# Four-layer Mamba scan with channel gating, followed by three attention layers

A Trainium2 kernel in Tile, and a series of changes to it. Each change is traced through the code, then its result is given.

The Mamba phase walks 64 units (4 layers, 8 images, 2 chunks of 512 tokens), each of 16 scan steps over two channel pairs and eight state groups. In a step, TensorE forms the inputs in PSUM (`forced`), ScalarE the decays, `product` multiplies the states by `ct` on GpSimd (on VectorE in the last two steps), and three steps later `summed` transposes and adds them into `y`; `leave` and `gate` bring `y` back and multiply it into `sz`. Beside the steps, the generators `weights`, `inward`, `onward`, `turn` and `outward` advance at the positions 0 to 63 listed in `BESIDE_SCAN`, each for a unit at its own offset. `InOrder` keeps TensorE, VectorE, ScalarE and GpSimd in program order, nearly all DMAs go through the unwrapped `nc.sync`, and Tile orders accesses and hands out the slots of each tag. The attention phase then runs on the spilled activations.

## The inputs

The reference program's inputs, by name, type and shape:

~~~text
x: float32 [8, 256, 32, 32]
L0_conv_ln_w: float32 [4, 256]
L0_conv_ln_b: float32 [4, 256]
L0_conv_in_proj_w: float32 [4, 1024, 256]
L0_conv_conv_w: float32 [4, 512, 4]
L0_conv_conv_b: float32 [4, 512]
L0_conv_x_proj_w: float32 [4, 48, 512]
L0_conv_dt_proj_w: float32 [4, 512, 16]
L0_conv_dt_proj_b: float32 [4, 512]
L0_conv_A_log: float32 [4, 512, 16]
L0_conv_D: float32 [4, 512]
L0_conv_out_proj_w: float32 [4, 256, 512]
L0_conv_se_w1: float32 [64, 256]
L0_conv_se_b1: float32 [64]
L0_conv_se_w2: float32 [256, 64]
L0_conv_se_b2: float32 [256]
L0_conv_bn_w: float32 [256]
L0_conv_bn_b: float32 [256]
L1_conv_w_proj: float32 [256, 768]
L1_conv_b_proj: float32 [768]
L1_conv_w_out: float32 [256, 256]
L1_conv_b_out: float32 [256]
L2_conv_Wq: float32 [256, 256]
L2_conv_bq: float32 [256]
L2_conv_Wk: float32 [256, 256]
L2_conv_bk: float32 [256]
L2_conv_Wv: float32 [256, 256]
L2_conv_bv: float32 [256]
L2_conv_gamma: float32 [1]
L3_conv_Wq: float32 [256, 256]
L3_conv_bq: float32 [256]
L3_conv_Wk: float32 [256, 256]
L3_conv_bk: float32 [256]
L3_conv_Wv: float32 [256, 256]
L3_conv_bv: float32 [256]
L3_conv_Wo: float32 [256, 256]
L3_conv_bo: float32 [256]
~~~

## The kernel

This version passes the check below. Parts that the changes do not touch are left out, as marked.

~~~python
import math
from contextlib import ExitStack
from itertools import chain
import numpy as np
import concourse.bass as bass
import concourse.tile as tile
from concourse import mybir
from concourse._compat import with_exitstack
from concourse.masks import make_identity
F32 = mybir.dt.float32
AF = mybir.ActivationFunctionType
ALU = mybir.AluOpType
AX = mybir.AxisListType
PSUM = bass.MemoryType.PSUM
DRAM = bass.MemoryType.DRAM
P = 128
B, C, HW = 8, 256, 1024
CT = C // P
T = 512
NCH = HW // T
NL, DI, DS, DTR, K = 4, 512, 16, 16, 4
DT = DI // P
NG = 2
TT = HW // P
H = P // 2
NB = T // P
NGR = DS // NG
X_B, X_C, XP = 32, 96, 112
V_CW, V_CB, V_DB, V_AL, V_D, V_LW, V_LB, V_N = 0, 16, 20, 24, 88, 92, 94, 96
G_SEB2, G_BNW, G_BNB, G_BQ1, G_BK1, G_BO1, G_BQ2, G_BK2, G_BQ3, G_BK3, G_BO3, G_N = range(0, 24, 2)
class InOrder:
    def __init__(self, tc, engine):
        self.tc, self.engine = tc, engine
    def __getattr__(self, name):
        def call(*args, **kwargs):
            return self.tc.keep_in_program_order(getattr(self.engine, name)(*args, **kwargs))
        return call
class Engines:
    def __init__(self, tc):
        nc = tc.nc
        self.tensor, self.vector, self.scalar, self.gpsimd = (InOrder(tc, e) for e in (nc.tensor, nc.vector, nc.scalar, nc.gpsimd))
        self.sync = nc.sync
LAG_Y = 3
PARTS = ("ct", "a", "bx0", "da0", "y", "z", "bx1", "da1", "b", "hc", "c", "d", "g")
BESIDE_SCAN = (
    ("weights", 2, (0, 0, 0, 11)),
    ("onward", 1, (1, 8, 8, 8, 8, 13, 19, 25, 27, 31, 35, 35, 41, 45, 46, 51)),
    ("turn", 1, (46, 49, 57, 58)),
    ("outward", -1, (6, 13, 16, 20, 23, 30, 32, 33, 35, 41, 48, 50, 53, 53, 57)),
    ("inward", 2, (0, 0, 3, 10, 15, 19, 19, 29, 29, 34, 39, 39, 44, 44, 44, 46, 49, 59, 63)),
)
DIAGONALS = (12, 24, 36, 39, 44, 48, 52, 56)
LAST_ON_VECTOR = (2, 1)
PROLOGUE = "WIIWIZZZWIWWIIIIIIIIIIIIIIIJOJOJOGJOJJOGJOOOJOOJJJTGCOGOJOGCGOJJOOTJDGJJJGTJT"
def mamba_phase(tc, ctx, a, spill, ident, gvec, stats):
    nc = Engines(tc)
    cst = ctx.enter_context(tc.tile_pool(name="m_cst", bufs=1))
    wp = ctx.enter_context(tc.tile_pool(name="m_w", bufs=1))
    wk1 = ctx.enter_context(tc.tile_pool(name="m_wk1", bufs=1))
    wk2 = ctx.enter_context(tc.tile_pool(name="m_wk2", bufs=2))
    wk5 = ctx.enter_context(tc.tile_pool(name="m_wk5", bufs=5))
    wk3 = ctx.enter_context(tc.tile_pool(name="m_wk3", bufs=3))
    dgp = ctx.enter_context(tc.tile_pool(name="m_dg", bufs=NGR + 2))
    dap = ctx.enter_context(tc.tile_pool(name="m_da", bufs=8))
    drp = ctx.enter_context(tc.tile_pool(name="m_dr", bufs=3, space=DRAM))
    dr1 = ctx.enter_context(tc.tile_pool(name="m_dr1", bufs=1, space=DRAM))
    ps_b = ctx.enter_context(tc.tile_pool(name="m_psb", bufs=2, space=PSUM))
    ps_y = ctx.enter_context(tc.tile_pool(name="m_psy", bufs=1, space=PSUM))
    ps_m = ctx.enter_context(tc.tile_pool(name="m_psm", bufs=2, space=PSUM))
    mean_w = cst.tile([P, P], F32, name="mean_w")
    nc.gpsimd.memset(mean_w, 1.0 / C)
    eps = cst.tile([P, 1], F32, name="eps")
    nc.gpsimd.memset(eps, 1e-5)
    twin = cst.tile([P, H], F32, name="twin")
    for r in range(2):
        nc.vector.tensor_copy(twin[r * H:(r + 1) * H, :], ident[r * H:(r + 1) * H, r * H:(r + 1) * H])
    HALF = H * NB * H * NG
    diagonals = [dr1.tile([(NGR + 1) * 2 * HALF], F32, name=f"diagonals{k}") for k in range(2)]
    zero = wk1.tile([P, CT, T], F32, name="zero", tag="res")[:, 0, :]
    nc.gpsimd.memset(zero, 0.0)
    se1 = cst.tile([P, CT, 64], F32, name="se1")
    se2 = cst.tile([64, C], F32, name="se2")
    seb1 = cst.tile([64, 1], F32, name="seb1")
    seb2 = cst.tile([P, CT], F32, name="seb2")
    def clear():
        for d in diagonals:
            for g in range(NGR + 1):
                nc.sync.dma_start(d[g * 2 * HALF:(g + 1) * 2 * HALF].rearrange("(p r) -> p r", p=P), zero)
            yield
        nc.sync.dma_start(se1, a["se_w1"])
        nc.sync.dma_start(se2, a["se_w2"])
        nc.sync.dma_start(seb1, a["se_b1"])
        nc.scalar.activation(seb2, gvec[:, G_SEB2:G_SEB2 + CT], AF.Identity, scale=-1.0)
    def weights(s):
        l = s["l"]
# ... lines 96 to 98 left out
        v = w["vec"] = wp.tile([P, V_N], F32, name=f"vec{l}", tag="vec", bufs=2)
        nc.sync.dma_start(v, a["m_vec"][l])
        w["in"] = wp.tile([P, CT, 2 * DI], F32, name=f"win{l}", tag="win")
        nc.sync.dma_start(w["in"], a["m_in"][l])
        yield
        w["A"] = wp.tile([P, DT * DS], F32, name=f"A{l}", tag="A", bufs=2)
        nc.scalar.activation(w["A"], v[:, V_AL:V_AL + DT * DS], AF.Exp)
        nc.scalar.activation(w["A"], w["A"], AF.Identity, scale=-1.0)
        yield
        w["dd"] = wp.tile([P, DT, H], F32, name=f"dd{l}", tag="dd", bufs=2)
        for j in range(DT):
            nc.gpsimd.tensor_scalar_mul(w["dd"][:, j, :], twin, v[:, V_D + j:V_D + j + 1])
        yield
        ps = ps_m.tile([P, T], F32, name=f"pib{l}", tag="mm")
# ... lines 113 to 116 left out
        w["ib"] = wp.tile([P, 2 * DT], F32, name=f"ib{l}", tag="ib")
        nc.scalar.copy(w["ib"], ps[:, :2 * DT])
        w["nb"] = wp.tile([P, DT], F32, name=f"nb{l}", tag="nb")
        nc.scalar.activation(w["nb"], w["ib"][:, :DT], AF.Identity, scale=-1.0)
        w["head"] = wp.tile([P, DT, K - 1], F32, name=f"head{l}", tag="head")
        w["cb"] = wp.tile([P, DT], F32, name=f"cb{l}", tag="cb")
        taps = v[:, V_CW:V_CW + DT * K].rearrange("p (j k) -> p k j", k=K)
        nc.gpsimd.tensor_tensor(w["head"][:, :, K - 2], taps[:, 0, :], w["nb"], ALU.mult)
        for k in range(1, K):
            nc.gpsimd.tensor_tensor(w["cb"], taps[:, 0, :] if k == 1 else w["cb"], taps[:, k, :], ALU.add)
            if k < K - 1:
                nc.gpsimd.tensor_tensor(w["head"][:, :, K - 2 - k], w["cb"], w["nb"], ALU.mult)
        nc.gpsimd.tensor_tensor(w["cb"], w["cb"], w["ib"][:, :DT], ALU.mult)
        nc.gpsimd.tensor_tensor(w["cb"], w["cb"], v[:, V_CB:V_CB + DT], ALU.add)
        yield
        for k in range(CT):
            nc.scalar.activation(w["in"][:, k, :], w["in"][:, k, :], AF.Identity, scale=v[:, V_LW + k:V_LW + k + 1])
    def x_weights(l, w):
        w["x"] = wp.tile([P, DT, XP], F32, name=f"wx{l}", tag="wx")
        nc.sync.dma_start(w["x"], a["m_x"][l])
    def dt_weights(l, w):
        w["dt"] = wp.tile([H + DTR, DI], F32, name=f"wdt{l}", tag="wdt")
        for r in range(2):
            nc.sync.dma_start(w["dt"][r * H:r * H + DTR, :], a["m_dt"][l])
    def out_weights(l, w):
        w["out"] = wp.tile([P, DT, C], F32, name=f"wo{l}", tag="wo")
        nc.sync.dma_start(w["out"], a["m_out"][l])
    def exp_ln_table():
        nc.scalar.preload_act_table_set("natural_log_exp_and_others")
    def tokens(t):
        return t.rearrange("p (b h t) -> p h b t", h=2, b=NB)
    def halves(t):
        return t.rearrange("p (h b t) -> p h b t", h=2, b=NB)
    def inward(s):
# ... lines 151 to 156 left out
        pmu = ps_m.tile([P, T], F32, name=f"pmu{u}", tag="mm")
        for k in range(CT):
            nc.tensor.matmul(pmu, lhsT=mean_w, rhs=x[:, k, :], start=(k == 0), stop=(k == CT - 1))
        xn = wk1.tile([P, CT, T], F32, name=f"xn{u}", tag="xn")
        nc.vector.tensor_tensor(xn, x, pmu.unsqueeze(1).to_broadcast([P, CT, T]), ALU.subtract)
        yield
        sq = wk1.tile([P, CT, T], F32, name=f"sq{u}", tag="sq")
        nc.scalar.activation(sq, xn, AF.Square)
        yield
        pvar = ps_m.tile([P, T], F32, name=f"pvar{u}", tag="mm")
        for k in range(CT):
            nc.tensor.matmul(pvar, lhsT=mean_w, rhs=sq[:, k, :], start=(k == 0), stop=(k == CT - 1))
        nc.scalar.activation(pvar, pvar, AF.Ln, bias=eps)
        nc.scalar.activation(pvar, pvar, AF.Exp, scale=-0.5)
        yield
        nc.vector.tensor_tensor(xn, xn, pvar.unsqueeze(1).to_broadcast([P, CT, T]), ALU.mult)
        yield
        def in_proj(e):
            ps = ps_m.tile([P, T], F32, name=f"pin{u}_{e}", tag="mm")
            for k in range(CT):
                nc.tensor.matmul(ps, lhsT=w["in"][:, k, e * P:(e + 1) * P], rhs=xn[:, k, :],
                                 start=(k == 0), stop=(k == CT - 1))
            return ps
        taps = w["vec"][:, V_CW:V_CW + DT * K].rearrange("p (j k) -> p j k", k=K)
        if c == 0:
            tail = st["tail"] = wk2.tile([P, DT, K - 1], F32, name=f"tail{u}", tag="tail")
            head = w["head"]
        else:
            tail = st["tail"]
            head = wk1.tile([P, DT, K - 1], F32, name=f"head{u}", tag="head")
            more = wk1.tile([P, DT, K - 1], F32, name=f"more{u}", tag="more")
            nc.gpsimd.tensor_tensor(head, tail, taps[:, :, 0:1].to_broadcast([P, DT, K - 1]), ALU.mult)
            for k in range(1, K - 1):
                n = K - 1 - k
                nc.gpsimd.tensor_tensor(more[:, :, :n], tail[:, :, k:], taps[:, :, k:k + 1].to_broadcast([P, DT, n]), ALU.mult)
                nc.gpsimd.tensor_tensor(head[:, :, :n], head[:, :, :n], more[:, :, :n], ALU.add)
        xin = s["xin"] = []
        for q in range(DT // 2):
            xin.append(wk5.tile([P, 2, T], F32, name=f"xin{u}_{q}", tag="xin"))
            for i in range(2):
                j = 2 * q + i
                ps = in_proj(j)
                nc.scalar.activation(xin[q][:, i, :], ps, AF.Identity, scale=taps[:, j, K - 1:K], bias=w["cb"][:, j:j + 1])
                if c == 0:
                    nc.scalar.copy(tail[:, j, :], ps[:, T - K + 1:])
                yield
                for k in range(K - 1):
                    n = K - 1 - k
                    nc.vector.scalar_tensor_tensor(xin[q][:, i, n:], ps[:, :T - n], taps[:, j, k:k + 1], xin[q][:, i, n:], ALU.mult, ALU.add)
                yield
            nc.gpsimd.tensor_tensor(xin[q][:, :, :K - 1], xin[q][:, :, :K - 1], head[:, 2 * q:2 * q + 2, :], ALU.add)
        sz = s["sz"] = wk3.tile([P, DT, T], F32, name=f"sz{u}", tag="sz")
        for e in range(DT):
            ps = in_proj(DT + e)
            nc.scalar.activation(sz[:, e, :], ps, AF.Identity, bias=w["ib"][:, DT + e:DT + e + 1])
            yield
        for q in range(DT // 2):
            nc.scalar.activation(xin[q], xin[q], AF.Silu)
        nc.scalar.activation(sz, sz, AF.Silu)
        exp_ln_table()
        yield
        pp = ps_m.tile([P, T], F32, name=f"pp{u}", tag="mm")
        for i in range(DT):
            nc.tensor.matmul(pp[:XP, :], lhsT=w["x"][:, i, :], rhs=xin[i // 2][:, i % 2, :], start=(i == 0), stop=(i == DT - 1))
        proj = s["proj"] = wk1.tile([XP, T], F32, name=f"proj{u}", tag="proj")
        nc.scalar.copy(tokens(proj), halves(pp[:XP, :]))
        cd = s["cd"] = drp.tile([DS, T], F32, name=f"cdr{u}", tag="cdr")
# ... lines 224 to 226 left out
    def onward(s):
# ... lines 228 to 230 left out
        def col(i):
            return w["vec"][:, i:i + 1]
        pb = ps_m.tile([P, NB, DS], F32, name=f"pb{u}", tag="mm")
        for k in range(NB):
            nc.tensor.transpose(pb[:, k, :], proj[X_B:X_B + DS, k * P:(k + 1) * P], ident[X_B:X_B + DS, X_B:X_B + DS])
        bt = s["bt"] = wk1.tile([P, NB, DS], F32, name=f"bt{u}", tag="bt")
        nc.scalar.copy(bt, pb)
        scatter(s)
        yield
        s["dt"], s["dtx"], s["dtxT"], s["dg"] = [], [], [], []
        for q in range(DT // 2):
            dt = wk3.tile([P, 2, T], F32, name=f"dt{u}_{q}", tag="dt")
            s["dt"].append(dt)
            e = wk1.tile([P, 2, T], F32, name=f"e{u}_{q}", tag="e")
            pds = [ps_m.tile([P, T], F32, name=f"pd{u}_{q}_{r}", tag="mm") for r in range(2)]
            for r in range(2):
                i = 2 * q + r
                nc.tensor.matmul(pds[r], lhsT=w["dt"][r * H:r * H + DTR, i * P:(i + 1) * P], rhs=tokens(proj[r * H:r * H + DTR, :]),
                                 start=True, stop=True)
            for r in range(2):
                nc.scalar.activation(e[:, r, :], pds[r], AF.Abs, bias=col(V_DB + 2 * q + r))
                nc.scalar.activation(dt[:, r, :], pds[r], AF.Relu, bias=col(V_DB + 2 * q + r))
            yield
            nc.scalar.activation(e, e, AF.Exp, scale=-1.0)
            one = wk1.tile([P, 2, T], F32, name=f"one{u}_{q}", tag="one")
            nc.scalar.activation(one, e, AF.Identity, bias=1.0)
            yield
            ln = wk1.tile([P, 2, T], F32, name=f"ln{u}_{q}", tag="sq")
            nc.scalar.activation(ln, one, AF.Ln)
            nc.scalar.activation(one, one, AF.Identity, scale=-1.0, bias=1.0)
            yield
            nc.gpsimd.tensor_tensor(e, e, one, ALU.add)
            yield
            nc.gpsimd.tensor_tensor(e, e, ln, ALU.add)
            yield
            nc.gpsimd.tensor_tensor(dt, dt, e, ALU.add)
            yield
            dtx = wk1.tile([P, 2, T], F32, name=f"dtx{u}_{q}", tag="dtx")
            for i in range(2):
                nc.gpsimd.tensor_tensor(tokens(dtx[:, i, :]), halves(dt[:, i, :]), halves(xin[q][:, i, :]), ALU.mult)
            s["dtx"].append(dtx)
            yield
    def turn(s):
        u = s["name"]
        for q in range(DT // 2):
            dtxT = wk3.tile([P, 2, NB, P], F32, name=f"dtxT{u}_{q}", tag="dtxT")
            s["dtxT"].append(dtxT)
            for i in range(2):
                pt = ps_m.tile([P, NB, P], F32, name=f"pt{u}_{q}_{i}", tag="mm")
                for k in range(NB):
                    nc.tensor.transpose(pt[:, k, :], s["dtx"][q][:, i, k * P:(k + 1) * P], ident)
                nc.scalar.copy(dtxT[:, i, :, :], pt)
                yield
    def scatter(s):
        d = s["dgd"] = diagonals[s["n"] % len(diagonals)]
        for h in range(2):
            for k in range(NB):
                at = h * HALF + k * H * NG
                to = d[at:at + NGR * 2 * HALF].rearrange("(g r) -> g r", g=NGR)[:, :H * (NB * H * NG + NG)]
                to = to.rearrange("g (p r) -> p g r", p=H)[:, :, :NG]
                nc.sync.dma_start(to, s["bt"][h * H:(h + 1) * H, k, :].rearrange("p (g j) -> p g j", j=NG))
    def diagonal(s):
        g = len(s["dg"])
        dg = dgp.tile([P, NB, H, NG], F32, name=f"dg{s['name']}_{g}", tag="dg")
        nc.sync.dma_start(dg, s["dgd"][g * 2 * HALF:(g + 1) * 2 * HALF].rearrange("(p b t j) -> p b t j", p=P, b=NB, t=H))
        s["dg"].append(dg)
    def load_x(s, what):
        x = wk2.tile([P, CT, T], F32, name=f"{what}{s['name']}", tag="x")
        b, c = s["b"], s["c"]
        src = a["x"][b].rearrange("(k p) t -> p k t", p=P)[:, :, c * T:(c + 1) * T] if s["l"] == 0 else spill[b][c]
        nc.sync.dma_start(x, src)
        return x
    def outward(s):
# ... lines 304 to 307 left out
        def project(m, q):
            if q == 0:
                po[m] = ps_m.tile([P, T], F32, name=f"po{u}_{m}", tag="mm")
            for i in range(2 * q, 2 * q + 2):
                nc.tensor.matmul(po[m], lhsT=w["out"][:, i, m * P:(m + 1) * P], rhs=s["sz"][:, i, :],
                                 start=(i == 0), stop=(i == DT - 1))
# ... lines 314 to 332 left out
        def load_gated(h):
            y = ys[h] = x if h == c else wk2.tile([P, CT, T], F32, name=f"sx{b}_{h}", tag="x")
            if h != c:
                nc.sync.dma_start(y, spill[b][h])
            r = rs[h] = wk1.tile([P, CT, T], F32, name=f"res{b}_{h}", tag="xn" if last and h == c else "res")
            nc.sync.dma_start(r, a["x"][b].rearrange("(k p) t -> p k t", p=P)[:, :, h * T:(h + 1) * T])
            return y, r
# ... lines 340 to 342 left out
        if c == 0:
            st["sm"] = wk2.tile([P, NCH, CT], F32, name=f"sm{b}", tag="sm")
# ... lines 345 to 348 left out
        p1 = ps_m.tile([P, T], F32, name=f"se1_{b}", tag="mm")
# ... lines 350 to 352 left out
        g1 = wk2.tile([64, 1], F32, name=f"g1_{b}", tag="g1")
        nc.scalar.activation(g1, p1[:64, 0:1], AF.Relu, scale=1.0 / HW, bias=seb1)
        yield
        p2 = ps_m.tile([P, T], F32, name=f"se2_{b}", tag="mm")
        for m in range(CT):
            nc.tensor.matmul(p2[:, m:m + 1], lhsT=se2[:, m * P:(m + 1) * P], rhs=g1, start=True, stop=True)
        g2 = wk2.tile([P, CT], F32, name=f"g2_{b}", tag="g2")
# ... lines 360 to 382 left out
    def gated(b, h, g2, y, r):
        yield
        for m in range(CT):
            nc.scalar.activation(y[:, m, :], y[:, m, :], AF.Identity, scale=g2[:, m:m + 1])
        yield
        nc.gpsimd.tensor_tensor(y, y, r, ALU.add)
# ... lines 389 to 393 left out
    def forced(s, q, g, i):
        bx = ps_b.tile([P, T, NG], F32, name=f"bx{s['name']}_{q}_{g}_{i}", tag="bx")
        for k in range(NB):
            for h in range(2):
                t = h * (T // 2) + k * H
                nc.tensor.matmul(bx[:, t:t + H, :], lhsT=s["dtxT"][q][h * H:(h + 1) * H, i, k, :], rhs=s["dg"][g][h * H:(h + 1) * H, k, :, :],
                                 start=True, stop=True)
        return bx
    def decays(s, q, g, i):
        das = []
        for j in range(NG):
            da = dap.tile([P, T], F32, name=f"da{s['name']}_{q}_{g}_{i}_{j}", tag="da")
            nn = (2 * q + i) * DS + NG * g + j
            nc.scalar.activation(da, s["dt"][q][:, i, :], AF.Exp, scale=s["w"]["A"][:, nn:nn + 1])
            das.append(da)
        return das
    def summed(s, q, g, j, h):
        if g == 0 and j == 0:
            s["y"] = [ps_y.tile([P, NB, 2, H], F32, name=f"y{s['name']}_{q}_{r}", tag=f"y{r}") for r in range(2)]
            for k in range(NB):
                for i in range(2):
                    for r in range(2):
                        nc.tensor.matmul(s["y"][r][:, k, i, :], lhsT=s["xin"][q][r * H:(r + 1) * H, i, k * P:(k + 1) * P],
                                         rhs=s["w"]["dd"][r * H:(r + 1) * H, 2 * q + i, :],
                                         start=(k == 0 and i == 0), stop=False, skip_group_check=True)
        last = g == NGR - 1 and j == NG - 1
        for k in range(NB):
            for i in range(2):
                for r in range(2):
                    nc.tensor.matmul(s["y"][r][:, k, i, :], lhsT=h[r * H:(r + 1) * H, i, j, k * P:(k + 1) * P], rhs=twin[r * H:(r + 1) * H, :],
                                     is_transpose=True, start=False, stop=(last and k == NB - 1 and i == 1), skip_group_check=True)
    def leave(s, q):
        s["yt"] = wk1.tile([P, 2, NB, P], F32, name=f"yt{s['name']}_{q}", tag="res")
        for r in range(2):
            nc.scalar.copy(s["yt"][:, r, :, :].rearrange("p b t -> p (b t)"), s["y"][r].rearrange("p b i t -> p (b i t)"))
    def gate(s, q):
        for r in range(2):
            z = s["sz"][:, 2 * q + r, :]
            back = ps_y.tile([P, NB, P], F32, name=f"back{s['name']}_{q}_{r}", tag=f"y{r}")
            for k in range(NB):
                nc.tensor.transpose(back[:, k, :], s["yt"][:, r, k, :], ident)
            nc.vector.tensor_tensor(z, back.rearrange("p b t -> p (b t)"), z, ALU.mult)
    units = []
    for l in range(NL):
        for b in range(B):
            st = {}
            for c in range(NCH):
                units.append({"l": l, "b": b, "c": c, "st": st, "n": len(units), "name": f"{l}_{b}_{c}", "last": (b, c) == (B - 1, NCH - 1)})
    steps = [(s, q, g) for s in units for q in range(DT // 2) for g in range(NGR)]
    per_unit = len(steps) // len(units)
    das, cts, hs = {}, {}, {}
    def broadcast(i):
        s, q, g = steps[i]
        ct = cts[i] = wk3.tile([P, NG, T], F32, name=f"ct{s['name']}_{q}_{g}", tag="ct")
        nc.sync.dma_start(ct, s["cd"][NG * g:NG * (g + 1), :].partition_broadcast(P))
    def decay(i, k):
        das[i, k] = decays(*steps[i], k)
    def state(i, k, bx):
        s, q, g = steps[i]
        if k == 0:
            hs[i] = wk3.tile([P, 2, NG, T], F32, name=f"h{s['name']}_{q}_{g}", tag="h", bufs=4)
        c, st = s["c"], s["st"]
        if c == 0 and "h" not in st:
            st["h"] = wk2.tile([P, DT // 2, NGR, 2, NG], F32, name=f"hc{s['name']}", tag="hc")
# ... lines 458 to 460 left out
    def product(i):
        s, q, g = steps[i]
        h = hs[i]
        if s["c"] < NCH - 1:
            nc.vector.tensor_reduce(s["st"]["h"][:, q, g, :, :], h[:, :, :, T - 1:T], AX.X, ALU.add)
        multiply = nc.vector.tensor_tensor if len(steps) - i in LAST_ON_VECTOR else nc.gpsimd.tensor_tensor
        multiply(h, h, cts.pop(i).unsqueeze(1).to_broadcast([P, 2, NG, T]), ALU.mult)
# ... lines 468 to 503 left out
    for i in range(len(steps) + per_unit):
        if i == len(steps) - 2:
            early["outward"] = outward(units[-1])
            for _ in range(2):
                next(early["outward"])
        n, at = divmod(i, per_unit)
        for part in PARTS:
            if part in "abcd":
                beside(n, 4 * at + "abcd".index(part))
            elif part == "ct":
                if 0 <= i + 2 < len(steps):
                    broadcast(i + 2)
            elif part[:2] == "da":
                if 0 <= i + 1 < len(steps):
                    decay(i + 1, int(part[2]))
            elif part[:2] == "bx":
                if 0 <= i < len(steps):
                    k = int(part[2])
                    state(i, k, forced(*steps[i], k))
            elif part == "hc":
                if 0 <= i < len(steps):
                    product(i)
            elif 0 <= i - LAG_Y < len(steps):
                s, q, g = steps[i - LAG_Y]
                if part == "y":
                    for j in range(NG):
                        summed(s, q, g, j, hs[i - LAG_Y])
                    del hs[i - LAG_Y]
                elif g == NGR - 1:
                    (leave if part == "z" else gate)(s, q)
ATT_W = ("wq1", "wk1", "wv1", "wo1", "wq2", "wk2", "wv2", "wq3", "wk3", "wv3", "wo3")
def bn_scale(nc, cst, gvec, stats):
    eps = cst.tile([P, 1], F32, name="eps2")
    nc.gpsimd.memset(eps, 1e-5)
    mv = cst.tile([P, CT, 2], F32, name="mv")
    bsc = cst.tile([P, CT], F32, name="bsc")
    for m in range(CT):
        nc.vector.bn_aggr(mv[:, m, :], stats[:, m, :])
    nc.scalar.activation(bsc, mv[:, :, 1], AF.Ln, bias=eps)
    nc.scalar.activation(bsc, bsc, AF.Exp, scale=-0.5)
    nc.vector.tensor_tensor(bsc, bsc, gvec[:, G_BNW:G_BNW + CT], ALU.mult)
    return mv, bsc
LAG = {1: 1, 2: 1}
PARTS_H = {
# ... lines 548 to 550 left out
BESIDE_H = {
# ... lines 552 to 575 left out
def attention_phase(tc, ctx, a, spill, ident, gvec, stats, out, top):
    nc = Engines(tc)
    cst = ctx.enter_context(tc.tile_pool(name="f_cst", bufs=1))
    xp = ctx.enter_context(tc.tile_pool(name="f_x", bufs=4))
    qp = ctx.enter_context(tc.tile_pool(name="f_q", bufs=3))
    kp = ctx.enter_context(tc.tile_pool(name="f_k", bufs=2))
    pp = ctx.enter_context(tc.tile_pool(name="f_p", bufs=10))
    zp = ctx.enter_context(tc.tile_pool(name="f_z", bufs=3))
    sp = ctx.enter_context(tc.tile_pool(name="f_s", bufs=2))
    ps_s = ctx.enter_context(tc.tile_pool(name="f_pss", bufs=2, space=PSUM))
    ps_o = ctx.enter_context(tc.tile_pool(name="f_pso", bufs=4, space=PSUM))
    def load(name, shape, src):
        t = cst.tile(shape, F32, name=name)
        nc.sync.dma_start(t, src)
        return t
    xs = {}
    def load_x(b):
        x = xs[b] = xp.tile([P, CT, HW], F32, name=f"fx{b}", tag="x")
        for h in range(NCH):
            nc.sync.dma_start(x[:, :, h * T:(h + 1) * T], spill[b][h])
# ... lines 596 to 598 left out
    ones = cst.tile([P, P], F32, name="ones")
    nc.gpsimd.memset(ones, 1.0)
    least = cst.tile([P, T], F32, name="least")
    nc.gpsimd.memset(least, 1.0)
    most = cst.tile([P, T], F32, name="most")
    nc.gpsimd.memset(most, 1.0)
    shift = cst.tile([P, 1], F32, name="shift")
    nc.gpsimd.memset(shift, -40.0)
    mv, bsc = bn_scale(nc, cst, gvec, stats)
    nmu = cst.tile([P, CT], F32, name="nmu")
    nc.scalar.activation(nmu, mv[:, :, 0], AF.Identity, scale=-1.0)
    def gcol(i):
        return gvec[:, i:i + 1]
    def extremes(z):
        nc.vector.tensor_tensor(least, z, least, ALU.min)
        nc.vector.tensor_tensor(most, z, most, ALU.max)
    def project(name, wt, m, x, half):
        ps = ps_o.tile([P, T], F32, name=name, tag="o")
        for k in range(CT):
            nc.tensor.matmul(ps, lhsT=wt[:, k, m * P:(m + 1) * P], rhs=x[:, k, half * T:(half + 1) * T],
                             start=(k == 0), stop=(k == CT - 1))
        return ps
    def qkv(n, b, x, bq, bk, s):
        u = f"{n}_{b}"
        q = s["q"] = qp.tile([P, CT, HW], F32, name=f"fq{u}", tag="q")
        k = s["k"] = kp.tile([P, CT, HW], F32, name=f"fk{u}", tag="k") if bk is not None else None
        v = s["v"] = qp.tile([P, TT, C], F32, name=f"fv{u}", tag="v")
        for m in range(CT):
# ... lines 627 to 635 left out
            for t in range(0, TT, 2):
                ps = ps_o.tile([P, 2, C], F32, name=f"fwv{u}_{t}", tag="o")
# ... lines 638 to 643 left out
    def heads(n, b, s, D, scale):
# ... lines 645 to 649 left out
        def weights(i):
            m, half, kt = steps[i]
            scs = [ps_s.tile([P, 2, T], F32, name=f"fs{u}_{i}_{j}", tag="s") for j in range(pairs)]
# ... lines 653 to 657 left out
            for j in range(pairs):
                p = pp.tile([P, 2, T], F32, name=f"fp{u}_{i}_{j}", tag="p")
                nc.scalar.activation(p, scs[j], AF.Exp, scale=scale)
                ps.append(p)
        def product(i):
            m, half, kt = steps[i]
            if kt == 0:
                acc[m, half] = ps_o.tile([P, T], F32, name=f"fo{u}_{m}_{half}", tag="o")
            if kt == 1:
                acc[m, half, "z"] = [zp.tile([P, 2, T], F32, name=f"fz{u}_{m}_{half}_{j}", tag="z") for j in range(pairs)]
            ps = probs[i]
            for h in range(2 * pairs):
                r = h * D
                nc.tensor.matmul(acc[m, half][r:r + D, :], lhsT=v[:, kt, m * P + r:m * P + r + D], rhs=ps[h // 2][:, h % 2, :],
                                 start=(kt == 0), stop=(kt == TT - 1))
            if kt:
                for j in range(pairs):
                    add = nc.gpsimd.tensor_tensor if j else nc.vector.tensor_tensor
                    add(acc[m, half, "z"][j], acc[m, half, "z"][j] if kt > 1 else probs[i - 1][j], ps[j], ALU.add)
                del probs[i - 1]
            if kt == TT - 1:
                del probs[i]
                summed.append((m, half))
        def divide(m, half):
            z = ps_o.tile([P, T], F32, name=f"fzs{u}_{m}_{half}", tag="o")
            for h in range(2 * pairs):
                r = h * D
                nc.tensor.matmul(z[r:r + D, :], lhsT=ones[:, :D], rhs=acc[m, half, "z"][h // 2][:, h % 2, :], start=True, stop=True)
            rec = sp.tile([P, T], F32, name=f"frec{u}_{m}_{half}", tag="rec")
            nc.vector.reciprocal(rec, z)
            nc.vector.tensor_tensor(q[:, m, half * T:(half + 1) * T], acc.pop((m, half)), rec, ALU.mult)
            extremes(z)
# ... lines 690 to 704 left out
    def residual(b, x, s):
        for m in range(CT):
            for half in range(2):
                sl = slice(half * T, (half + 1) * T)
                ps = project(f"fpo1_{b}_{m}_{half}", w["wo1"], m, s["q"], half)
                nc.vector.scalar_tensor_tensor(x[:, m, sl], ps, gcol(G_BO1 + m), x[:, m, sl], ALU.add, ALU.add)
                yield
    def output(b, s):
        for m in range(CT):
            for half in range(2):
                sl = slice(half * T, (half + 1) * T)
                ps = project(f"fpo3_{b}_{m}_{half}", w["wo3"], m, s["q"], half)
                y = sp.tile([P, T], F32, name=f"fy3_{b}_{m}_{half}", tag="y")
                nc.vector.tensor_scalar(y, ps, gcol(G_BO3 + m), None, ALU.add)
                nc.sync.dma_start(out[b, m * P:(m + 1) * P, sl], y)
                yield
    def layer2(b, x):
# ... lines 722 to 726 left out
        def weights(half, a):
            sc = ps_s.tile([P, 2, T], F32, name=f"fs2{b}_{half}_{a}", tag="s")
# ... lines 729 to 733 left out
            p = probs[half, a] = pp.tile([P, 2, T], F32, name=f"fp2{b}_{half}_{a}", tag="p")
            nc.scalar.activation(p, sc, AF.Exp, bias=shift, scale=-1.0)
            yield
        def product(half, a):
            if a == 0:
                acc["o"] = [ps_o.tile([P, T], F32, name=f"fo2{b}_{half}_{m}", tag="o") for m in range(CT)]
            p = probs[half, a]
            for m in range(CT):
                for j in range(2):
                    nc.tensor.matmul(acc["o"][m], lhsT=v[:, 2 * a + j, m * P:(m + 1) * P], rhs=p[:, j, :],
                                     start=(a == 0 and j == 0), stop=(a == TT // 2 - 1 and j == 1))
                if m == 0:
                    yield
            if a == 1:
                acc["z"] = zp.tile([P, 2, T], F32, name=f"fz2{b}_{half}", tag="z2", bufs=2)
            if a:
                nc.gpsimd.tensor_tensor(acc["z"], acc["z"] if a > 1 else probs[half, 0], p, ALU.add)
                probs.pop((half, a - 1))
            if a == TT // 2 - 1:
                nc.gpsimd.tensor_tensor(acc["z"][:, 0, :], acc["z"][:, 0, :], acc["z"][:, 1, :], ALU.add)
            yield
        def divide(half):
            z = ps_o.tile([P, T], F32, name=f"fzs2{b}_{half}", tag="o")
            nc.tensor.matmul(z, lhsT=ones, rhs=acc["z"][:, 0, :], start=True, stop=True)
            rec = sp.tile([P, T], F32, name=f"fr2{b}_{half}", tag="rec")
# ... lines 759 to 794 left out
    def end(i):
        if i:
            n, b = order[i - 1]
            if n == 1:
                yield from residual(b, xs[b], state[1, b])
                yield from layer2(b, xs[b])
            else:
                yield from output(b, state[3, b])
    def begins(i):
        if i + 1 < len(order):
            n, b = order[i + 1]
            if n == 1:
                yield from begin(b, state[1, b])
            else:
                yield from qkv(3, b, xs[b], gvec[:, G_BQ3:G_BQ3 + CT], gvec[:, G_BK3:G_BK3 + CT], state[3, b])
# ... lines 810 to 817 left out
    w["wq2"] = cst.tile([P, CT, C], F32, name="wqk2")
    bias2 = cst.tile([P, CT], F32, name="bias2")
    def weights2():
        nc.scalar.activation(w["wv2"], w["wv2"], AF.Identity, scale=gamma)
        nc.scalar.activation(bv[2], bv[2], AF.Identity, scale=gamma)
        for m in range(CT):
            ps = ps_o.tile([P, T], F32, name=f"wqk2_{m}", tag="o")
# ... lines 825 to 828 left out
            ps = ps_o.tile([P, T], F32, name=f"bias2_{m}", tag="o")
# ... lines 830 to 834 left out
    for i, (n, b) in enumerate(order):
        D = 64 if n == 1 else 32
# ... lines 837 to 847 left out
    ends = cst.tile([P, 2], F32, name="ends")
# ... lines 849 to 852 left out
    low = cst.tile([P, 1], F32, name="low")
    nc.vector.tensor_tensor(low, ends[:, 0:1], ends[:, 1:2], ALU.mult)
    ps = ps_o.tile([P, T], F32, name="fcount", tag="o")
    nc.tensor.matmul(ps[0:1, 0:1], lhsT=low, rhs=ones[:, 0:1], start=True, stop=True)
    nc.vector.tensor_scalar(top, ps[0:1, 0:1], P - 0.5, None, ALU.is_lt)
def general_attention(tc, ctx, a, spill, ident, gvec, stats, out):
    nc = tc.nc
    xp = ctx.enter_context(tc.tile_pool(name="a_x", bufs=2))
    cst = ctx.enter_context(tc.tile_pool(name="a_cst", bufs=1))
    qp = ctx.enter_context(tc.tile_pool(name="a_q", bufs=1))
    pp = ctx.enter_context(tc.tile_pool(name="a_p", bufs=3))
    tp = ctx.enter_context(tc.tile_pool(name="a_t", bufs=2))
    sp = ctx.enter_context(tc.tile_pool(name="a_s", bufs=2))
    ps_s = ctx.enter_context(tc.tile_pool(name="a_pss", bufs=2, space=PSUM))
    ps_t = ctx.enter_context(tc.tile_pool(name="a_pst", bufs=2, space=PSUM))
    ps_o = ctx.enter_context(tc.tile_pool(name="a_pso", bufs=2, space=PSUM))
    def load(name, shape, src):
        t = cst.tile(shape, F32, name=name)
        nc.sync.dma_start(t, src)
        return t
# ... lines 873 to 876 left out
    ones = cst.tile([P, P], F32, name="g_ones")
    nc.gpsimd.memset(ones, 1.0)
    mv, bsc = bn_scale(nc, cst, gvec, stats)
    def gcol(i):
        return gvec[:, i:i + 1]
    def project(name, wt, m, x, half):
        ps = ps_o.tile([P, T], F32, name=name, tag="o")
        for k in range(CT):
            nc.tensor.matmul(ps, lhsT=wt[:, k, m * P:(m + 1) * P], rhs=x[:, k, half * T:(half + 1) * T],
                             start=(k == 0), stop=(k == CT - 1))
        return ps
    def attention(n, b, x, gq, gk, heads, scale, op, finish):
        u = f"{n}_{b}"
        D = C // heads
        q = qp.tile([P, CT, HW], F32, name=f"q{u}", tag="q")
        k = qp.tile([P, CT, HW], F32, name=f"k{u}", tag="k")
# ... lines 893 to 899 left out
        va = qp.tile([P, TT, heads, 2 * D if 2 * D <= P else D], F32, name=f"va{u}", tag="va")
        if 2 * D <= P:
            nc.gpsimd.memset(va[:, :, :, D:], 1.0)
        for t in range(TT):
            ps = ps_o.tile([P, T], F32, name=f"pv{u}_{t}", tag="o")
# ... lines 905 to 909 left out
        def operands(h):
            if D > P:
                return [(q[:, m, :], k[:, m, :]) for m in range(CT)]
            r = h * D % P
            return [(q[r:r + D, h * D // P, :], k[r:r + D, h * D // P, :])]
        def weights(h, t):
            s = ps_s.tile([P, HW], F32, name=f"s{u}_{h}_{t}", tag="s")
# ... lines 917 to 921 left out
            e = sp.tile([P, 1], F32, name=f"e{u}_{h}_{t}", tag="e", bufs=4)
            nc.vector.tensor_reduce(e, s, AX.X, op, negate=(op == ALU.max))
            p = pp.tile([P, HW], F32, name=f"p{u}_{h}_{t}", tag="p")
            nc.scalar.activation(p, s, AF.Exp, bias=e, scale=1.0 if op == ALU.max else -1.0)
            return p
        def turn(h, t, p, pt):
            for g in range(2):
                ps = ps_t.tile([P, TT // 2, P], F32, name=f"t{u}_{h}_{t}_{g}", tag="t")
                for j in range(TT // 2):
                    kt = g * TT // 2 + j
                    nc.tensor.transpose(ps[:, j, :], p[:, kt * P:(kt + 1) * P], ident)
                qc = t % (TT // 2) * P
                copy = nc.scalar.copy if g else nc.vector.tensor_copy
                copy(pt[:, g * TT // 2:(g + 1) * TT // 2, qc:qc + P], ps)
        def product(h, half, pt):
            def accumulate(name, rows, lhsT):
                o = ps_o.tile([P, T], F32, name=name, tag="o")
                for kt in range(TT):
                    nc.tensor.matmul(o[:rows, :], lhsT=lhsT(kt), rhs=pt[:, kt, :], start=(kt == 0), stop=(kt == TT - 1))
                return o
            name = f"o{u}_{h}_{half}"
            if 2 * D <= P:
                o = accumulate(name, 2 * D, lambda kt: va[:, kt, h, :])
                finish(h, half, [o[:D, :]], o[D:2 * D, :])
            else:
                sums = accumulate(name, P, lambda kt: ones)
                finish(h, half, [accumulate(f"{name}_{m}", P, lambda kt: va[:, kt, 0, m * P:(m + 1) * P]) for m in range(CT)], sums)
        steps = [(h, t) for h in range(heads) for t in range(TT)]
        ps_, pts = {}, {}
        for i in range(len(steps) + 2):
            if i < len(steps):
                ps_[i] = weights(*steps[i])
            if 0 <= i - 1 < len(steps):
                h, t = steps[i - 1]
                half = t // (TT // 2)
                if t % (TT // 2) == 0:
                    pts[h, half] = tp.tile([P, TT, T], F32, name=f"pt{u}_{h}_{half}", tag="pt")
# ... lines 959 to 964 left out
    def normalized(n, b, heads, res):
        D = C // heads
        def finish(h, half, os, sums):
            sl = slice(half * T, (half + 1) * T)
            rec = sp.tile([D, T], F32, name=f"rec{n}_{b}_{h}_{half}", tag="rec")
            nc.vector.reciprocal(rec, sums)
            r = h * D % P
            nc.vector.tensor_tensor(res[r:r + D, h * D // P, sl], os[0], rec, ALU.mult)
        return finish
    def layer1(b, x):
        res = qp.tile([P, CT, HW], F32, name=f"res1_{b}", tag="res")
        attention(1, b, x, G_BQ1, G_BK1, 4, 64 ** -0.5, ALU.max, normalized(1, b, 4, res))
        for m in range(CT):
            for half in range(2):
                sl = slice(half * T, (half + 1) * T)
                ps = project(f"po1_{b}_{m}_{half}", w["wo1"], m, res, half)
                nc.vector.scalar_tensor_tensor(x[:, m, sl], ps, gcol(G_BO1 + m), x[:, m, sl], ALU.add, ALU.add)
    def layer2(b, x):
        def finish(h, half, os, sums):
            sl = slice(half * T, (half + 1) * T)
            rec = sp.tile([P, T], F32, name=f"rec2_{b}_{half}", tag="rec")
            nc.vector.reciprocal(rec, sums)
            for m in range(CT):
                t = sp.tile([P, T], F32, name=f"t2_{b}_{half}_{m}", tag="t")
                nc.vector.tensor_tensor(t, os[m], rec, ALU.mult)
                nc.vector.scalar_tensor_tensor(x[:, m, sl], t, gamma, x[:, m, sl], ALU.mult, ALU.add)
        attention(2, b, x, G_BQ2, G_BK2, 1, 1.0, ALU.min, finish)
    def layer3(b, x):
        nc.gpsimd.tensor_tensor(x, x, pe, ALU.add)
        res = qp.tile([P, CT, HW], F32, name=f"res3_{b}", tag="res")
        attention(3, b, x, G_BQ3, G_BK3, 8, 32 ** -0.5, ALU.max, normalized(3, b, 8, res))
        for m in range(CT):
            for half in range(2):
                sl = slice(half * T, (half + 1) * T)
                ps = project(f"po3_{b}_{m}_{half}", w["wo3"], m, res, half)
                y = sp.tile([P, T], F32, name=f"y3_{b}_{m}_{half}", tag="t")
                nc.scalar.activation(y, ps, AF.Identity, bias=gcol(G_BO3 + m))
                nc.sync.dma_start(out[b, m * P:(m + 1) * P, sl], y)
    for b in range(B):
        x = xp.tile([P, CT, HW], F32, name=f"gx{b}", tag="x")
# ... lines 1005 to 1013 left out
def tile_kernel(ctx: ExitStack, tc: tile.TileContext, a, out):
    nc = tc.nc
    top = ctx.enter_context(tc.tile_pool(name="top", bufs=1))
    ident = top.tile([P, P], F32, name="ident")
    make_identity(nc, ident)
    gvec = top.tile([P, G_N], F32, name="gvec")
    nc.sync.dma_start(gvec, a["g_vec"])
    stats = top.tile([P, CT, B * NCH * 6], F32, name="stats")
    flag = top.tile([1, 1], mybir.dt.int32, name="flag")
    dr = ctx.enter_context(tc.tile_pool(name="spill", bufs=1, space=DRAM))
    spill = [[dr.tile([P, CT, T], F32, name=f"spill{b}_{c}") for c in range(NCH)] for b in range(B)]
# ... lines 1025 to 1032 left out
def position_encoding():
    c, h, w = C, 32, 32
    d = c // 2
    div = np.exp(np.arange(0.0, d, 2, dtype=np.float32) * np.float32(-(math.log(10000.0) / d)))
    pw = np.arange(w, dtype=np.float32)[:, None] * div
    ph = np.arange(h, dtype=np.float32)[:, None] * div
    pe = np.zeros((c, h, w), np.float32)
    pe[0:d:2] = np.sin(pw).T[:, None, :]
    pe[1:d:2] = np.cos(pw).T[:, None, :]
    pe[d::2] = np.sin(ph).T[:, :, None]
    pe[d + 1::2] = np.cos(ph).T[:, :, None]
    return pe.reshape(CT, P, HW).transpose(1, 0, 2)
def layout(i):
    i = {k: np.asarray(v) for k, v in i.items()}
    m = {k[8:]: v for k, v in i.items() if k.startswith("L0_conv_")}
    def lhs(w):
        *lead, o, n = w.shape
        w = w.reshape(*lead, o, n // P, P)
        return np.moveaxis(w, (-1, -2, -3), (-3, -2, -1))
    def vec(v):
        return np.moveaxis(v.reshape(*v.shape[:-1], -1, P), -1, -2)
    def tiles(w):
        L, n, k = w.shape
        return w.reshape(L, n // P, P, k).transpose(0, 2, 1, 3).reshape(L, P, -1)
    swap = np.arange(DI).reshape(DT // 2, 2, 2, H).transpose(0, 2, 1, 3).reshape(DI)
    m["in_proj_w"] = np.concatenate([m["in_proj_w"][:, :DI], m["in_proj_w"][:, DI + swap]], axis=1)
    m["out_proj_w"] = m["out_proj_w"][:, :, swap]
    xw = np.zeros((NL, XP, DI), np.float32)
    for at, n in ((0, 0), (X_B, DTR), (H, 0), (X_C, DTR + DS)):
        xw[:, at:at + 16] = m["x_proj_w"][:, n:n + 16]
    wp1 = i["L1_conv_w_proj"].reshape(C, 4, 3, 64).transpose(2, 0, 1, 3).reshape(3, CT, P, C).transpose(0, 2, 1, 3)
    bp1 = i["L1_conv_b_proj"].reshape(4, 3, 64).transpose(1, 0, 2).reshape(3, C)
    return {
        "x": i["x"].reshape(B, C, HW),
        "m_vec": np.concatenate(
            [tiles(m["conv_w"]), vec(m["conv_b"]), vec(m["dt_proj_b"]), tiles(m["A_log"]), vec(m["D"]), vec(m["ln_w"]), vec(m["ln_b"])], axis=2
        ),
        "m_in": lhs(m["in_proj_w"]),
        "m_x": lhs(xw),
        "m_dt": m["dt_proj_w"].transpose(0, 2, 1),
# ... lines 1073 to 1075 left out
        "se_w2": m["se_w2"].T,
        "g_vec": np.concatenate(
            [vec(v) for v in (m["se_b2"], m["bn_w"], m["bn_b"], bp1[0], bp1[1], i["L1_conv_b_out"], i["L2_conv_bq"], i["L2_conv_bk"],
                              i["L3_conv_bq"], i["L3_conv_bk"], i["L3_conv_bo"])], axis=1
        ),
        "wq1": wp1[0],
# ... lines 1082 to 1093 left out
def kernel(**inputs):
# ... lines 1095 to 1098 left out
    a = {k[3:]: nc.dram_tensor(k, v.shape, F32, kind="ExternalInput").ap() for k, v in arrays.items()}
    out = nc.dram_tensor("out", (B, C, HW), F32, kind="ExternalOutput").ap()
# ... lines 1101 to 1105 left out
~~~

## The check

Each version is built for the chip and then run in the instruction-level simulator with its race detector on. The run must end, and the outputs must be finite and agree with the reference within bounds. A version can fail by a data race (a PSUM bank conflict among them), a semaphore race, a deadlock, NaN or inf, wrong values, a read of memory that it has not written, or a refusal by the build. The simulator fills memory that was never written with NaN and refuses most reads of bytes that still belong to an earlier tile. Tile gives a tile its slot at its first write; tiles of one tag take their slots in the order in which the code first writes them, while other ready work may be reordered; a deadlock over slots is found when the kernel is built.

## Change 1, to the kernel above

~~~diff
--- before.py
+++ after.py
@@ -41,13 +41,13 @@
         self.tensor, self.vector, self.scalar, self.gpsimd = (InOrder(tc, e) for e in (nc.tensor, nc.vector, nc.scalar, nc.gpsimd))
         self.sync = nc.sync
 LAG_Y = 3
-PARTS = ("ct", "a", "bx0", "da0", "y", "z", "bx1", "da1", "b", "hc", "c", "d", "g")
+PARTS = ("ct", "a", "bx0", "da0", "y", "z", "bx1", "da1", "b", "hc", "c", "g", "d")
 BESIDE_SCAN = (
     ("weights", 2, (0, 0, 0, 11)),
     ("onward", 1, (1, 8, 8, 8, 8, 13, 19, 25, 27, 31, 35, 35, 41, 45, 46, 51)),
     ("turn", 1, (46, 49, 57, 58)),
-    ("outward", -1, (6, 13, 16, 20, 23, 30, 32, 33, 35, 41, 48, 50, 53, 53, 57)),
-    ("inward", 2, (0, 0, 3, 10, 15, 19, 19, 29, 29, 34, 39, 39, 44, 44, 44, 46, 49, 59, 63)),
+    ("outward", -1, (6, 15, 18, 20, 23, 30, 32, 33, 35, 41, 48, 50, 53, 53, 57)),
+    ("inward", 2, (0, 0, 3, 16, 18, 19, 19, 29, 29, 34, 39, 39, 44, 44, 44, 46, 49, 59, 63)),
 )
 DIAGONALS = (12, 24, 36, 39, 44, 48, 52, 56)
 LAST_ON_VECTOR = (2, 1)
@@ -395,9 +395,10 @@
         bx = ps_b.tile([P, T, NG], F32, name=f"bx{s['name']}_{q}_{g}_{i}", tag="bx")
         for k in range(NB):
             for h in range(2):
-                t = h * (T // 2) + k * H
-                nc.tensor.matmul(bx[:, t:t + H, :], lhsT=s["dtxT"][q][h * H:(h + 1) * H, i, k, :], rhs=s["dg"][g][h * H:(h + 1) * H, k, :, :],
-                                 start=True, stop=True)
+                for r in range(2):
+                    t = h * (T // 2) + k * H
+                    nc.tensor.matmul(bx[r * H:(r + 1) * H, t:t + H, :], lhsT=s["dtxT"][q][h * H:(h + 1) * H, i, k, r * H:(r + 1) * H],
+                                     rhs=s["dg"][g][h * H:(h + 1) * H, k, :, :], start=True, stop=True)
         return bx
     def decays(s, q, g, i):
         das = []
@@ -429,7 +430,7 @@
     def gate(s, q):
         for r in range(2):
             z = s["sz"][:, 2 * q + r, :]
-            back = ps_y.tile([P, NB, P], F32, name=f"back{s['name']}_{q}_{r}", tag=f"y{r}")
+            back = ps_m.tile([P, NB, P], F32, name=f"back{s['name']}_{q}_{r}", tag="mm")
             for k in range(NB):
                 nc.tensor.transpose(back[:, k, :], s["yt"][:, r, k, :], ident)
             nc.vector.tensor_tensor(z, back.rearrange("p b t -> p (b t)"), z, ALU.mult)
@@ -523,6 +524,9 @@
             elif part == "hc":
                 if 0 <= i < len(steps):
                     product(i)
+            elif part == "g":
+                if 0 <= i - LAG_Y - 1 < len(steps) and steps[i - LAG_Y - 1][2] == NGR - 1:
+                    gate(*steps[i - LAG_Y - 1][:2])
             elif 0 <= i - LAG_Y < len(steps):
                 s, q, g = steps[i - LAG_Y]
                 if part == "y":
@@ -530,7 +534,7 @@
                         summed(s, q, g, j, hs[i - LAG_Y])
                     del hs[i - LAG_Y]
                 elif g == NGR - 1:
-                    (leave if part == "z" else gate)(s, q)
+                    leave(s, q)
 ATT_W = ("wq1", "wk1", "wv1", "wo1", "wq2", "wk2", "wv2", "wq3", "wk3", "wv3", "wo3")
 def bn_scale(nc, cst, gvec, stats):
     eps = cst.tile([P, 1], F32, name="eps2")
~~~

The change splits each `forced` matmul into two 64-row halves, moves `back` to the `mm` tag, runs `gate` one step later before part `d`, and shifts some `outward` and `inward` entries. Two things are to be checked: whether the two `mm` slots serve `back` and the other `mm` tiles without a circular wait, and whether `gate` writes `sz` before `outward` projects it.

The last `gate` of unit 0 runs at step 15 + `LAG_Y` + 1 = 19, part `g`. There `back` asks for `mm`, and the second `outward` entry, 15, is part `d` right after it. The tensor queue stops earlier in step 19, so neither place decides.

What decides is the tag `sq` of `m_wk1`, with one slot. In period n = 1, `inward` for unit 3 writes `sq` at position 3, its third entry: the list has 19 entries and the printed body 18 parts, so the load of `x` in the lines left out is a part of its own. Its readers, the `pvar` matmuls, form the next entry, moved from 10 to 16: part `a` of step 20. `onward` for unit 2 writes `ln`, also tagged `sq`, in its fourth entry, position 8: part `a` of step 18.

ScalarE keeps program order, so the `leave` copies of step 18, part `z`, stand behind `ln`. They free tag `y0` (bufs=1) from unit 0's second half. At step 19, part `y`, `summed` starts unit 1's `y` and needs that slot. So `ln` waits for `pvar`, `pvar` stands behind `summed` on TensorE, `summed` waits for `leave`, and `leave` stands behind `ln`. The circle is closed.

Verdict: it deadlocks.

Result: the version deadlocked.

~~~text
DeadlockException: Deadlock detected!
Tile win1_22581 (needed by I-22582, InstDMACopy from kernel.py::102) is waiting for a slot of tag 'win' of pool 'm_w' (bufs=1); all of that tag's slots are held by win0_139.
Tile wx1_22591 (needed by I-22592, InstDMACopy from kernel.py::136) is waiting for a slot of tag 'wx' of pool 'm_w' (bufs=1); all of that tag's slots are held by wx0_141.
Tile wdt1_24306 (needed by I-24307, InstDMACopy from kernel.py::140) is waiting for a slot of tag 'wdt' of pool 'm_w' (bufs=1); all of that tag's slots are held by wdt0_291.
Tile wo1_25704 (needed by I-25705, InstDMACopy from kernel.py::143) is waiting for a slot of tag 'wo' of pool 'm_w' (bufs=1); all of that tag's slots are held by wo0_490.
[cut]
~~~

## Change 2, to the kernel above

~~~diff
--- before.py
+++ after.py
@@ -41,17 +41,17 @@
         self.tensor, self.vector, self.scalar, self.gpsimd = (InOrder(tc, e) for e in (nc.tensor, nc.vector, nc.scalar, nc.gpsimd))
         self.sync = nc.sync
 LAG_Y = 3
-PARTS = ("ct", "a", "bx0", "da0", "y", "z", "bx1", "da1", "b", "hc", "c", "d", "g")
+PARTS = ("a", "bx0", "y", "z", "ct", "da0", "g", "da1", "bx1", "b", "c", "d", "hc")
 BESIDE_SCAN = (
     ("weights", 2, (0, 0, 0, 11)),
-    ("onward", 1, (1, 8, 8, 8, 8, 13, 19, 25, 27, 31, 35, 35, 41, 45, 46, 51)),
-    ("turn", 1, (46, 49, 57, 58)),
-    ("outward", -1, (6, 13, 16, 20, 23, 30, 32, 33, 35, 41, 48, 50, 53, 53, 57)),
-    ("inward", 2, (0, 0, 3, 10, 15, 19, 19, 29, 29, 34, 39, 39, 44, 44, 44, 46, 49, 59, 63)),
+    ("onward", 1, (1, 3, 11, 14, 15, 16, 23, 26, 29, 31, 31, 34, 39, 46, 52, 52)),
+    ("turn", 1, (44, 60, 62, 62)),
+    ("outward", -1, (2, 15, 18, 21, 22, 23, 26, 26, 27, 27, 30, 30, 31, 33, 62)),
+    ("inward", 2, (0, 0, 1, 6, 13, 20, 20, 26, 26, 26, 35, 35, 38, 39, 42, 45, 49, 52, 54)),
 )
-DIAGONALS = (12, 24, 36, 39, 44, 48, 52, 56)
+DIAGONALS = (16, 17, 19, 24, 45, 59, 61, 62)
 LAST_ON_VECTOR = (2, 1)
-PROLOGUE = "WIIWIZZZWIWWIIIIIIIIIIIIIIIJOJOJOGJOJJOGJOOOJOOJJJTGCOGOJOGCGOJJOOTJDGJJJGTJT"
+PROLOGUE = "WWWIIIWIIWZIJIIZIIZIIIIIIIJIIJOOGOJOOOJOJOGJJGJJCOJJGOJOJOOJJOJGCGTJOTGGJTODT"
 def mamba_phase(tc, ctx, a, spill, ident, gvec, stats):
     nc = Engines(tc)
     cst = ctx.enter_context(tc.tile_pool(name="m_cst", bufs=1))
@@ -395,9 +395,10 @@
         bx = ps_b.tile([P, T, NG], F32, name=f"bx{s['name']}_{q}_{g}_{i}", tag="bx")
         for k in range(NB):
             for h in range(2):
-                t = h * (T // 2) + k * H
-                nc.tensor.matmul(bx[:, t:t + H, :], lhsT=s["dtxT"][q][h * H:(h + 1) * H, i, k, :], rhs=s["dg"][g][h * H:(h + 1) * H, k, :, :],
-                                 start=True, stop=True)
+                for r in range(2):
+                    t = h * (T // 2) + k * H
+                    nc.tensor.matmul(bx[r * H:(r + 1) * H, t:t + H, :], lhsT=s["dtxT"][q][h * H:(h + 1) * H, i, k, r * H:(r + 1) * H],
+                                     rhs=s["dg"][g][h * H:(h + 1) * H, k, :, :], start=True, stop=True)
         return bx
     def decays(s, q, g, i):
         das = []
~~~

The change reorders `PARTS`, replaces the `BESIDE_SCAN`, `DIAGONALS` and `PROLOGUE` schedules, and splits each `forced` matmul into two 64-row halves. Two things are to be checked: whether `turn` can free the single `dtx` slot without needing GpSimd work queued behind the `onward` write that waits for it, and whether the earlier `diagonal` loads obtain their `dg` slots without a circular wait.

The 15th `onward` entry, position 52, is the GpSimd write of the second `dtx`; tag `dtx` has one slot. `turn` reads the first `dtx` at 44 and 60, so GpSimd stands still from step 13, part `a`, until TensorE reaches step 15, part `a`. Between them TensorE holds `forced` for steps 13 and 14, `summed` for steps 10 and 11, and the `pp` matmuls at 54. The products that `summed` reads were issued in `hc` of steps 10 and 11, and the GpSimd adds into `xin` before position 52. Nothing on the way to 60 stands behind the waiting write.

Tag `dg` has `NGR + 2` = 10 slots, eight of them with unit n. The loads at 16 and 17 take the spares. Those at 19 and 24 need `dg[0]` and `dg[1]` of unit n, last read by `forced` at steps 8 and 9, which use tiles loaded a period earlier. `self.sync = nc.sync` is not wrapped, so `broadcast` may pass a waiting load. The later loads need steps 10 to 13, and the new tiles are first read in unit n + 1.

Verdict: it passes the check.

Result: the version passed the check.

## Change 3, to the kernel above

This one passes the check and is taken as given; later changes start from it.

~~~diff
--- before.py
+++ after.py
@@ -41,17 +41,18 @@
         self.tensor, self.vector, self.scalar, self.gpsimd = (InOrder(tc, e) for e in (nc.tensor, nc.vector, nc.scalar, nc.gpsimd))
         self.sync = nc.sync
 LAG_Y = 3
-PARTS = ("ct", "a", "bx0", "da0", "y", "z", "bx1", "da1", "b", "hc", "c", "d", "g")
+CONV_Q = 1
+PARTS = ("bx0", "y", "ct", "z", "g", "da0", "bx1", "a", "da1", "b", "c", "hc", "d")
 BESIDE_SCAN = (
-    ("weights", 2, (0, 0, 0, 11)),
-    ("onward", 1, (1, 8, 8, 8, 8, 13, 19, 25, 27, 31, 35, 35, 41, 45, 46, 51)),
-    ("turn", 1, (46, 49, 57, 58)),
-    ("outward", -1, (6, 13, 16, 20, 23, 30, 32, 33, 35, 41, 48, 50, 53, 53, 57)),
-    ("inward", 2, (0, 0, 3, 10, 15, 19, 19, 29, 29, 34, 39, 39, 44, 44, 44, 46, 49, 59, 63)),
+    ("weights", 2, (0, 0, 0, 0, 11)),
+    ("onward", 1, (0, 3, 9, 9, 13, 14, 21, 28, 29, 38, 43, 43, 46, 48, 50, 63)),
+    ("turn", 1, (42, 51, 60, 63)),
+    ("outward", -1, (2, 9, 12, 16, 16, 20, 25, 29, 30, 33, 43, 47, 48, 48, 56)),
+    ("inward", 2, (5, 5, 15, 21, 21, 25, 27, 32, 39, 41, 41, 47, 47, 47, 49, 49, 54, 55, 59)),
 )
-DIAGONALS = (12, 24, 36, 39, 44, 48, 52, 56)
+DIAGONALS = (21, 28, 29, 33, 37, 48, 60, 61)
 LAST_ON_VECTOR = (2, 1)
-PROLOGUE = "WIIWIZZZWIWWIIIIIIIIIIIIIIIJOJOJOGJOJJOGJOOOJOOJJJTGCOGOJOGCGOJJOOTJDGJJJGTJT"
+PROLOGUE = "WIIWZIWIWIWWIIIJIZIIIIIIIIIJJIOOJOGJOJOCOGGJJJJJJOOZCDJJOOJJGOGGTTJOGOOOGJOJTT"
 def mamba_phase(tc, ctx, a, spill, ident, gvec, stats):
     nc = Engines(tc)
     cst = ctx.enter_context(tc.tile_pool(name="m_cst", bufs=1))
@@ -109,6 +110,11 @@
         for j in range(DT):
             nc.gpsimd.tensor_scalar_mul(w["dd"][:, j, :], twin, v[:, V_D + j:V_D + j + 1])
         yield
+        w["taps"] = wp.tile([P, 2 * CONV_Q, K, H], F32, name=f"taps{l}", tag="taps")
+        for j in range(2 * CONV_Q):
+            for k in range(K):
+                nc.gpsimd.tensor_scalar_mul(w["taps"][:, j, k, :], twin, v[:, V_CW + j * K + k:V_CW + j * K + k + 1])
+        yield
         ps = ps_m.tile([P, T], F32, name=f"pib{l}", tag="mm")
         for e in range(2 * DT):
             for k in range(CT):
@@ -185,14 +191,44 @@
             tail = st["tail"]
             head = wk1.tile([P, DT, K - 1], F32, name=f"head{u}", tag="head")
             more = wk1.tile([P, DT, K - 1], F32, name=f"more{u}", tag="more")
-            nc.gpsimd.tensor_tensor(head, tail, taps[:, :, 0:1].to_broadcast([P, DT, K - 1]), ALU.mult)
+            J = slice(2 * CONV_Q, DT)
+            N = DT - 2 * CONV_Q
+            nc.gpsimd.tensor_tensor(head[:, J, :], tail[:, J, :], taps[:, J, 0:1].to_broadcast([P, N, K - 1]), ALU.mult)
             for k in range(1, K - 1):
                 n = K - 1 - k
-                nc.gpsimd.tensor_tensor(more[:, :, :n], tail[:, :, k:], taps[:, :, k:k + 1].to_broadcast([P, DT, n]), ALU.mult)
-                nc.gpsimd.tensor_tensor(head[:, :, :n], head[:, :, :n], more[:, :, :n], ALU.add)
+                nc.gpsimd.tensor_tensor(more[:, J, :n], tail[:, J, k:], taps[:, J, k:k + 1].to_broadcast([P, N, n]), ALU.mult)
+                nc.gpsimd.tensor_tensor(head[:, J, :n], head[:, J, :n], more[:, J, :n], ALU.add)
         xin = s["xin"] = []
         for q in range(DT // 2):
             xin.append(wk5.tile([P, 2, T], F32, name=f"xin{u}_{q}", tag="xin"))
+            if q < CONV_Q:
+                raw = xin[q]
+                for i in range(2):
+                    j = 2 * q + i
+                    ps = in_proj(j)
+                    nc.scalar.activation(raw[:, i, :], ps, AF.Identity, bias=w["ib"][:, j:j + 1])
+                    yield
+                conv = [ps_m.tile([P, T], F32, name=f"conv{u}_{q}_{r}", tag="mm") for r in range(2)]
+                def tap(k, to, source, stop=False):
+                    for r in range(2):
+                        for i in range(2):
+                            nc.tensor.matmul(conv[r][i * H:(i + 1) * H, to], lhsT=w["taps"][r * H:(r + 1) * H, 2 * q + i, k, :],
+                                             rhs=source(slice(r * H, (r + 1) * H), i), start=(k == K - 1 and to.start == 0), stop=stop)
+                if c == 0:
+                    past = st["past", q] = wk2.tile([P, 2, K - 1], F32, name=f"past{u}_{q}", tag=f"past{q}")
+                    nc.scalar.copy(past, raw[:, :, T - K + 1:])
+                for n in range(K):
+                    tap(K - 1 - n, slice(n, T), lambda rows, i: raw[rows, i, :T - n], stop=(c == 0 and n == K - 1))
+                    if n == 1:
+                        yield
+                if c:
+                    past = st["past", q]
+                    for n in range(1, K):
+                        tap(K - 1 - n, slice(0, n), lambda rows, i: past[rows, i, K - 1 - n:], stop=(n == K - 1))
+                for r in range(2):
+                    nc.scalar.activation(xin[q][:, r, :], conv[r], AF.Identity, bias=w["vec"][:, V_CB + 2 * q + r:V_CB + 2 * q + r + 1])
+                yield
+                continue
             for i in range(2):
                 j = 2 * q + i
                 ps = in_proj(j)
@@ -252,16 +288,16 @@
                 nc.scalar.activation(dt[:, r, :], pds[r], AF.Relu, bias=col(V_DB + 2 * q + r))
             yield
             nc.scalar.activation(e, e, AF.Exp, scale=-1.0)
-            one = wk1.tile([P, 2, T], F32, name=f"one{u}_{q}", tag="one")
+            one = wk1.tile([P, 2, T], F32, name=f"one{u}_{q}", tag="sq")
             nc.scalar.activation(one, e, AF.Identity, bias=1.0)
             yield
-            ln = wk1.tile([P, 2, T], F32, name=f"ln{u}_{q}", tag="sq")
-            nc.scalar.activation(ln, one, AF.Ln)
+            for r in range(2):
+                ln = ps_m.tile([P, T], F32, name=f"ln{u}_{q}_{r}", tag="mm")
+                nc.scalar.activation(ln, one[:, r, :], AF.Ln)
+                nc.vector.tensor_tensor(dt[:, r, :], ln, dt[:, r, :], ALU.add)
+                yield
             nc.scalar.activation(one, one, AF.Identity, scale=-1.0, bias=1.0)
-            yield
             nc.gpsimd.tensor_tensor(e, e, one, ALU.add)
-            yield
-            nc.gpsimd.tensor_tensor(e, e, ln, ALU.add)
             yield
             nc.gpsimd.tensor_tensor(dt, dt, e, ALU.add)
             yield
@@ -1055,7 +1091,9 @@
         L, n, k = w.shape
         return w.reshape(L, n // P, P, k).transpose(0, 2, 1, 3).reshape(L, P, -1)
     swap = np.arange(DI).reshape(DT // 2, 2, 2, H).transpose(0, 2, 1, 3).reshape(DI)
-    m["in_proj_w"] = np.concatenate([m["in_proj_w"][:, :DI], m["in_proj_w"][:, DI + swap]], axis=1)
+    part = np.concatenate([swap[:2 * P * CONV_Q], np.arange(2 * P * CONV_Q, DI)])
+    m["in_proj_w"] = np.concatenate([m["in_proj_w"][:, part], m["in_proj_w"][:, DI + swap]], axis=1)
+    m["conv_w"] = m["conv_w"][:, part]
     m["out_proj_w"] = m["out_proj_w"][:, :, swap]
     xw = np.zeros((NL, XP, DI), np.float32)
     for at, n in ((0, 0), (X_B, DTR), (H, 0), (X_C, DTR + DS)):
~~~

## Change 4, on top of change 3

~~~diff
--- before.py
+++ after.py
@@ -191,13 +191,11 @@
             tail = st["tail"]
             head = wk1.tile([P, DT, K - 1], F32, name=f"head{u}", tag="head")
             more = wk1.tile([P, DT, K - 1], F32, name=f"more{u}", tag="more")
-            J = slice(2 * CONV_Q, DT)
-            N = DT - 2 * CONV_Q
-            nc.gpsimd.tensor_tensor(head[:, J, :], tail[:, J, :], taps[:, J, 0:1].to_broadcast([P, N, K - 1]), ALU.mult)
+            nc.gpsimd.tensor_tensor(head, tail, taps[:, :, 0:1].to_broadcast([P, DT, K - 1]), ALU.mult)
             for k in range(1, K - 1):
                 n = K - 1 - k
-                nc.gpsimd.tensor_tensor(more[:, J, :n], tail[:, J, k:], taps[:, J, k:k + 1].to_broadcast([P, N, n]), ALU.mult)
-                nc.gpsimd.tensor_tensor(head[:, J, :n], head[:, J, :n], more[:, J, :n], ALU.add)
+                nc.gpsimd.tensor_tensor(more[:, :, :n], tail[:, :, k:], taps[:, :, k:k + 1].to_broadcast([P, DT, n]), ALU.mult)
+                nc.gpsimd.tensor_tensor(head[:, :, :n], head[:, :, :n], more[:, :, :n], ALU.add)
         xin = s["xin"] = []
         for q in range(DT // 2):
             xin.append(wk5.tile([P, 2, T], F32, name=f"xin{u}_{q}", tag="xin"))
~~~

The change makes the GpSimd computation of `head` and `more` cover all `DT` channel groups instead of only those from `2 * CONV_Q` on. Two things are to be checked: whether every column of `tail` that these instructions read was written in the `c == 0` unit, and whether the `head` columns below `2 * CONV_Q` stay out of `xin`.

In a `c == 0` unit `tail` is a fresh `[P, DT, K - 1]` tile, 4 × 3 = 12 floats per partition. Its one writer is `nc.scalar.copy(tail[:, j, :], ps[:, T - K + 1:])`, in the loop below the `continue` of `if q < CONV_Q:`. With `CONV_Q = 1`, q = 0 leaves through that `continue` and saves its last columns in `past`; only q = 1 arrives, with j = 2 and 3. Groups 0 and 1, six of the twelve floats, have no writer.

The following `c == 1` unit takes the same tile from `st["tail"]`. The new first instruction multiplies all of `tail` into `head`, and `tail[:, :, k:]` in the loop again spans all four groups. For unit 0_0_1 this is the first tile of its tag, so groups 0 and 1 are memory that was never written, and the read is refused.

`head` enters `xin` only as `head[:, 2 * q:2 * q + 2, :]` with q = 1, and the products stay within their group. On a chip the stray values would reach no output; the rule on unwritten memory alone is broken.

Verdict: it reads memory that it has not written, or goes out of bounds.

Result: the version read memory that it had not written, or went out of bounds.

~~~text
RuntimeError: Attempt to read data for sbuf tensor tail0_0_0_217 (id: 31) accessed memory that's partially uninitialized
~~~
